# A change to a kernel

A Trainium2 kernel in Tile for eight cores. Each change is traced through the code before it is run; then its result is given, and at the end why.

## The inputs

From the reference program:

~~~python
kernel_name = 'mk_seq_preln_d2_jaxref_r8_156705'
~~~

The reference program's inputs, by name, type and shape, before any split over the cores:

~~~text
L0_attn_x: bfloat16 [2, 512, 512]
L0_attn_Wq: bfloat16 [512, 512]
L0_attn_Wk: bfloat16 [512, 128]
L0_attn_Wv: bfloat16 [512, 128]
L0_attn_Wo: bfloat16 [512, 512]
L0_ffn_w1q: bfloat16 [1376, 128]
L0_ffn_a1: bfloat16 [2, 512]
L0_ffn_b1: bfloat16 [1376, 2]
L0_ffn_w3q: bfloat16 [1376, 128]
L0_ffn_a3: bfloat16 [2, 512]
L0_ffn_b3: bfloat16 [1376, 2]
L0_ffn_w2q: bfloat16 [512, 344]
L0_ffn_a2: bfloat16 [2, 1376]
L0_ffn_b2: bfloat16 [512, 2]
L1_attn_wq: bfloat16 [512, 4096]
L1_attn_wk: bfloat16 [512, 1024]
L1_attn_wv: bfloat16 [512, 1024]
L1_attn_wo: bfloat16 [4096, 512]
L1_ffn_w_gate_up: bfloat16 [2752, 512]
L1_ffn_w_down: bfloat16 [512, 1376]
~~~

## The kernel

This version passes the check below.

~~~python
import numpy as np
import ml_dtypes
import concourse.bass as bass
from concourse import mybir
A = mybir.AluOpType
AF = mybir.ActivationFunctionType
BF = mybir.dt.bfloat16
F32 = mybir.dt.float32
NPBF = ml_dtypes.bfloat16
ALL8 = ("core_a", "core_b", "hbm")
GROUPS = [list(range(8))]
NEG = -1.0e30
EPS = 1e-5
KO = [0, 512, 896, 1152]
def input_shard_spec():
    return {
        "L0_attn_x": ("core_a", None, None),
        "L1_attn_wq": (None, ALL8),
        "L1_attn_wk": (None, ALL8),
        "L1_attn_wv": (None, ALL8),
        "L1_ffn_w_gate_up": (ALL8, None),
        "L1_ffn_w_down": (ALL8, None),
    }
def _tables():
    t = np.arange(512, dtype=np.float32)
    inv0 = (1.0 / 500000.0 ** (np.arange(0, 16, 2, dtype=np.float32) / 16)).astype(np.float32)
    f0 = t[:, None] * inv0[None, :]
    c0, s0 = np.cos(f0), np.sin(f0)
    rope0 = np.concatenate([c0, c0, s0, -s0], axis=1).astype(np.float32)
    HD = 128
    inv = 1.0 / 500000.0 ** (np.arange(0, HD, 2, dtype=np.float64) / HD)
    wl = 2.0 * np.pi / inv
    smooth = (1024 / wl - 1.0) / (4.0 - 1.0)
    sc = np.where(wl > 1024.0, inv / 8.0, inv)
    mid = (wl <= 1024.0) & (wl >= 256.0)
    sc = np.where(mid, (1 - smooth) * inv / 8.0 + smooth * inv, sc).astype(np.float32)
    f1 = sc[:, None] * t[None, :]
    cos1 = np.concatenate([np.cos(f1), np.cos(f1)], axis=0)
    sin1 = np.concatenate([np.sin(f1), -np.sin(f1)], axis=0)
    own = np.zeros((8, 128, 32), np.float32)
    msk = np.zeros((8, 128, 128), np.float32)
    for c in range(8):
        j = c % 4
        for i in range(4):
            for r in range(32):
                own[c, i * 32 + r] = rope0[i * 128 + 32 * j + r]
        for r in range(32):
            row = np.where(np.arange(128) > 32 * j + r, NEG, 0.0)
            for h in range(4):
                msk[c, h * 32 + r] = row
    mask1 = np.where(np.arange(128)[None, :] > np.arange(128)[:, None], NEG, 0.0)
    return dict(
        rope0=rope0,
        own=own.reshape(1024, 32),
        msk=msk.reshape(1024, 128).astype(NPBF),
        cs1=np.stack([cos1, sin1], axis=1).reshape(128, 1024).astype(NPBF),
        cst=np.concatenate([np.eye(128), np.kron(np.ones((4, 4)), np.eye(32)), mask1], axis=1).astype(NPBF),
    )
def kernel(tc, ins, outs):
    nc = tc.nc
    out = outs[0]
    T = _tables()
    d_rope0 = nc.inline_tensor(T["rope0"], name="rope0_tab")
    d_own = nc.inline_tensor(T["own"], name="own_tab")
    d_msk = nc.inline_tensor(T["msk"], name="msk_tab")
    d_cs1 = nc.inline_tensor(T["cs1"], name="cs1_tab")
    d_cst = nc.inline_tensor(T["cst"], name="cst_tab")
    x = ins["L0_attn_x"]
    from contextlib import ExitStack
    with ExitStack() as es:
        es.enter_context(nc.allow_low_precision(reason="bf16 operands, fp32 accumulation"))
        es.enter_context(nc.allow_non_contiguous_dma(reason="tiny lora factors"))
        P = es.enter_context(tc.sbuf_pool(name="persist", bufs=1))
        W = es.enter_context(tc.sbuf_pool(name="work", bufs=2))
        psA = es.enter_context(tc.psum_pool(name="psA", bufs=3))
        psB = es.enter_context(tc.psum_pool(name="psB", bufs=2))
        psC = es.enter_context(tc.psum_pool(name="psC", bufs=2))
        psP = es.enter_context(tc.psum_pool(name="psP", bufs=1))
        def pA():
            return psA.tile([128, 512], F32, name="pA")
        def pB():
            return psB.tile([128, 512], F32, name="pB")
        def pC():
            return psC.tile([128, 512], F32, name="pC")
        def pCb():
            return psC.tile([128, 1024], BF, name="pC")
        def pP():
            return psP.tile([128, 512], F32, name="pP")
        def pPb():
            return psP.tile([128, 1024], BF, name="pP")
        pid = nc.partition_id()
        offj = (pid % 4) * 32
        xb = P.tile([128, 4, 512], BF, name="xb", tag="e0")
        xo = P.tile([128, 512], BF, name="xo")
        cst = P.tile([128, 384], BF, name="cst")
        ident, A32, mask1 = cst[:, 0:128], cst[:, 128:256], cst[:, 256:384]
        for i in range(4):
            eng = nc.sync if i % 2 == 0 else nc.scalar
            eng.dma_start(out=xb[:, i, :], in_=x[0, i * 128 : (i + 1) * 128, :])
        nc.scalar.dma_start(out=cst[:], in_=d_cst[:])
        wkv = P.tile([128, 4, 256], BF, name="wkv")
        nc.sync.dma_start(out=wkv[:, :, 0:128], in_=ins["L0_attn_Wk"].rearrange("(c p) d -> p c d", p=128))
        nc.scalar.dma_start(out=wkv[:, :, 128:256], in_=ins["L0_attn_Wv"].rearrange("(c p) d -> p c d", p=128))
        rope0 = P.tile([128, 4, 32], F32, name="rope0")
        nc.sync.dma_start(out=rope0[:], in_=d_rope0.rearrange("(i p) f -> p i f", p=128))
        wq0 = P.tile([128, 4, 512], BF, name="wq0", tag="e2")
        nc.sync.dma_start(out=wq0[:], in_=ins["L0_attn_Wq"].rearrange("(c p) d -> p c d", p=128))
        ropeo = P.tile([128, 32], F32, name="ropeo")
        nc.gpsimd.dma_start(out=ropeo[:], in_=d_own[bass.ds(pid * 128, 128), :])
        mt0 = P.tile([128, 512], BF, name="mt0")
        maskB = mt0[:, 384:512]
        nc.gpsimd.dma_start(out=maskB, in_=d_msk[bass.ds(pid * 128, 128), :])
        wgu_s = P.tile([128, 3, 512], BF, name="wgu_s", tag="k3")
        wgu = ins["L1_ffn_w_gate_up"]
        nc.sync.dma_start(out=wgu_s[:, 0:2, :], in_=wgu[0:256, :].rearrange("(t p) d -> p t d", p=128))
        nc.sync.dma_start(out=wgu_s[0:88, 2, :], in_=wgu[256:344, :])
        wd_s = P.tile([64, 1376], BF, name="wd_s", tag="k4")
        nc.sync.dma_start(out=wd_s[:], in_=ins["L1_ffn_w_down"][:, :])
        w13 = P.tile([128, 2, 11, 128], BF, name="w13", tag="e5")
        for g, nm in enumerate(("L0_ffn_w1q", "L0_ffn_w3q")):
            nc.sync.dma_start(out=w13[:, g, 0:10, :], in_=ins[nm][0:1280, :].rearrange("(t p) d -> p t d", p=128))
            nc.sync.dma_start(out=w13[0:96, g, 10, :], in_=ins[nm][1280:1376, :])
        w2s = P.tile([128, 4, 344], BF, name="w2s")
        nc.sync.dma_start(out=w2s[:], in_=ins["L0_ffn_w2q"].rearrange("(t p) f -> p t f", p=128))
        wo0 = P.tile([128, 4, 512], BF, name="wo0", tag="e3")
        wo0v = ins["L0_attn_Wo"].rearrange("(k h d) n -> k h d n", k=8, h=4)
        for k in range(8):
            nc.sync.dma_start(out=wo0[16 * k : 16 * k + 16, :, :], in_=wo0v[k].rearrange("h d n -> d h n"))
        a13 = P.tile([4, 512], BF, name="a13")
        b13 = P.tile([4, 2, 1376], BF, name="b13", tag="e4")
        nc.gpsimd.memset(b13[:], 0.0)
        for g, (na, nb) in enumerate((("L0_ffn_a1", "L0_ffn_b1"), ("L0_ffn_a3", "L0_ffn_b3"))):
            nc.sync.dma_start(out=a13[2 * g : 2 * g + 2, :], in_=ins[na][:, :])
            nc.sync.dma_start(out=b13[2 * g : 2 * g + 2, g, :], in_=ins[nb].rearrange("f c -> c f"))
        a2s = P.tile([2, 1376], BF, name="a2s")
        b2t = P.tile([2, 512], BF, name="b2t")
        nc.sync.dma_start(out=a2s[:], in_=ins["L0_ffn_a2"][:, :])
        nc.sync.dma_start(out=b2t[:], in_=ins["L0_ffn_b2"].rearrange("f c -> c f"))
        wq1 = P.tile([128, 4, 512], BF, name="wq1")
        nc.sync.dma_start(out=wq1[:], in_=ins["L1_attn_wq"].rearrange("(c p) d -> p c d", p=128))
        wkv1 = P.tile([128, 4, 256], BF, name="wkv1")
        nc.sync.dma_start(out=wkv1[:, :, 0:128], in_=ins["L1_attn_wk"].rearrange("(c p) d -> p c d", p=128))
        nc.sync.dma_start(out=wkv1[:, :, 128:256], in_=ins["L1_attn_wv"].rearrange("(c p) d -> p c d", p=128))
        cs1 = P.tile([128, 2, 512], BF, name="cs1")
        nc.sync.dma_start(out=cs1[:], in_=d_cs1.rearrange("p (c t) -> p c t", c=2))
        wo1t = P.tile([128, 32, 512], BF, name="wo1t")
        wov = ins["L1_attn_wo"].rearrange("(h p) n -> p h n", p=128)
        def wo1(hd):
            return wo1t[:, hd, :]
        half = P.tile([128, 4], F32, name="half")
        nc.vector.memset(half[:], -0.5)
        Kp = P.tile([128, 4, 8, 32], BF, name="Kp", tag="k0")
        nc.vector.memset(Kp[:], 0.0)
        nc.vector.memset(Kp[:, :, :, 16:17], -1.0)
        Qp = P.tile([128, 2, 4, 4, 32], BF, name="Qp", tag="k1")
        nc.vector.memset(Qp[:], 0.0)
        mp = P.tile([128, 2, 4, 128], BF, name="mp", tag="k2")
        nc.gpsimd.memset(mp[:], 0.0)
        Va = P.tile([128, 4, 8, 17], BF, name="Va")
        nc.gpsimd.memset(Va[:, :, :, 16:17], 1.0)
        nc.gpsimd.memset(mt0[:, 0:384], 0.0)
        mt1 = P.tile([128, 512], BF, name="mt1")
        Va1 = P.tile([128, 2, 4, 128], BF, name="Va1")
        def layernorm(src, dst):
            st = W.tile([128, 6], F32, name="st", bufs=4)
            mv = W.tile([128, 2], F32, name="mv", bufs=4)
            rs = W.tile([128, 1], F32, name="rs", bufs=4)
            nc.vector.bn_stats(out=st[:], in_=src)
            nc.vector.bn_aggr(out=mv[:], in_=st[:])
            nc.vector.tensor_scalar(rs[:], mv[:, 1:2], EPS, None, op0=A.add)
            nc.gpsimd.tensor_tensor(rs[:], rs[:], half[:, 0:1], op=A.pow)
            nc.vector.tensor_scalar(dst, src, mv[:, 0:1], rs[:], op0=A.subtract, op1=A.mult)
        def transpose4(src, dst, eng):
            pt = pCb()
            for c in range(4):
                nc.tensor.transpose(pt[:, c * 128 : (c + 1) * 128], src[:, c * 128 : (c + 1) * 128], ident)
            pv = pt[:, 0:512].rearrange("p (c t) -> p c t", c=4)
            if eng == "v":
                nc.vector.tensor_copy(dst, pv)
            else:
                nc.scalar.copy(dst, pv)
        xT = P.tile([128, 4, 512], BF, name="xT", tag="e1")
        xoT = P.tile([128, 4, 128], BF, name="xoT")
        KT = [P.tile([128, 512], BF, name=f"KT{g}") for g in range(2)]
        QT = [P.tile([128, 4, 4, 32], BF, name=f"QT{g}") for g in range(2)]
        QTa = [P.tile([128, 4, 4, 32], BF, name=f"QTa{g}") for g in range(2)]
        mv0 = P.tile([128, 4, 2], F32, name="mv0")
        rs0 = P.tile([128, 4], F32, name="rs0")
        for i2 in range(2):
            for i in (2 * i2, 2 * i2 + 1):
                st = W.tile([128, 6], F32, name="st", bufs=4)
                nc.vector.bn_stats(out=st[:], in_=xb[:, i, :])
                nc.vector.bn_aggr(out=mv0[:, i, :], in_=st[:])
            i = 2 * i2
            nc.vector.tensor_scalar(rs0[:, i : i + 2], mv0[:, i : i + 2, 1], EPS, None, op0=A.add)
            nc.gpsimd.tensor_tensor(rs0[:, i : i + 2], rs0[:, i : i + 2], half[:, 0:2], op=A.pow)
        for i2 in range(2):
            kv = pA()
            for ii in range(2):
                i = 2 * i2 + ii
                xn = W.tile([128, 512], BF, name="xn", tag="xn", bufs=3)
                nc.vector.tensor_scalar(xn[:], xb[:, i, :], mv0[:, i, 0:1], rs0[:, i : i + 1], op0=A.subtract, op1=A.mult)
                transpose4(xn, xT[:, :, i * 128 : (i + 1) * 128], "s")
                for c in range(4):
                    nc.tensor.matmul(kv[:, ii * 256 : ii * 256 + 256], lhsT=xT[:, c, i * 128 : (i + 1) * 128], rhs=wkv[:, c, :], start=(c == 0), stop=(c == 3))
            kvv = kv[:].rearrange("p (i v k d) -> p i v k d", i=2, v=2, k=8)
            t1 = W.tile([128, 512], F32, name="rt1", tag="f32", bufs=4)
            t2 = W.tile([128, 512], F32, name="rt2", tag="f32", bufs=4)
            t1v = t1[:, 0:256].rearrange("p (i k d) -> p i k d", i=2, k=8)
            t2v = t2[:, 0:256].rearrange("p (i k d) -> p i k d", i=2, k=8)
            tab = rope0[:, 2 * i2 : 2 * i2 + 2, :]
            nc.vector.tensor_tensor(t1v, kvv[:, :, 0], tab[:, :, 0:16].unsqueeze(2).to_broadcast([128, 2, 8, 16]), op=A.mult)
            nc.vector.tensor_tensor(t2v, kvv[:, :, 0], tab[:, :, 16:32].unsqueeze(2).to_broadcast([128, 2, 8, 16]), op=A.mult)
            kd = Kp[:, 2 * i2 : 2 * i2 + 2]
            nc.vector.tensor_tensor(kd[..., 0:8], t1v[..., 0:8], t2v[..., 8:16], op=A.add)
            nc.vector.tensor_tensor(kd[..., 8:16], t1v[..., 8:16], t2v[..., 0:8], op=A.add)
            nc.scalar.copy(Va[:, 2 * i2 : 2 * i2 + 2, :, 0:16], kvv[:, :, 1])
        jv = nc.vector.snap((nc.vector.partition_id() % 4) * 32)
        for c in range(4):
            nc.vector.tensor_copy(
                xoT[:, c, :].rearrange("p (i r) -> p i r", i=4),
                xT[:, c, :].rearrange("p (i t) -> p i t", i=4)[:, :, bass.ds(jv, 32)],
            )
        qps = pA()
        for c in range(4):
            nc.tensor.matmul(qps[:], lhsT=xoT[:, c, :], rhs=wq0[:, c, :], start=(c == 0), stop=(c == 3))
        qv = qps[:].rearrange("p (n d) -> p n d", n=32)
        t1 = W.tile([128, 512], F32, name="rt1", tag="f32", bufs=4)
        t2 = W.tile([128, 512], F32, name="rt2", tag="f32", bufs=4)
        t1v = t1[:].rearrange("p (n d) -> p n d", n=32)
        t2v = t2[:].rearrange("p (n d) -> p n d", n=32)
        nc.vector.tensor_tensor(t1v, qv, ropeo[:, 0:16].unsqueeze(1).to_broadcast([128, 32, 16]), op=A.mult)
        nc.vector.tensor_tensor(t2v, qv, ropeo[:, 16:32].unsqueeze(1).to_broadcast([128, 32, 16]), op=A.mult)
        for g in range(2):
            qd = Qp[:, g].rearrange("p h s d -> p s h d")
            w1 = t1v[:, 16 * g : 16 * g + 16, :].rearrange("p (s h) d -> p s h d", h=4)
            w2 = t2v[:, 16 * g : 16 * g + 16, :].rearrange("p (s h) d -> p s h d", h=4)
            nc.vector.tensor_tensor(qd[..., 0:8], w1[..., 0:8], w2[..., 8:16], op=A.add)
            nc.vector.tensor_tensor(qd[..., 8:16], w1[..., 8:16], w2[..., 0:8], op=A.add)
        for i in range(4):
            nc.gpsimd.dma_start(out=xo[32 * i : 32 * i + 32, :], in_=x[0, bass.ds(offj + i * 128, 32), :])
        nc.gpsimd.memset(mt1[:, 0:384], 0.0)
        nc.gpsimd.tensor_copy(mt1[:, 384:512], mask1)
        for g in range(2):
            pt = pCb()
            for i in range(4):
                nc.tensor.transpose(pt[:, i * 128 : (i + 1) * 128], Kp[:, i, 4 * g : 4 * g + 4, :], ident)
            nc.scalar.copy(KT[g][:], pt[:, 0:512])
            pq = pCb()
            for h in range(4):
                nc.tensor.transpose(pq[:, h * 128 : (h + 1) * 128], Qp[:, g, h, :, :], ident)
            nc.vector.tensor_copy(
                QT[g][:].rearrange("p i h r -> p h i r"),
                pq[:, 0:512].rearrange("p (h i r) -> p h i r", h=4, i=4),
            )
        def gather(dst, src, pattern):
            with tc.collective(replica_groups=GROUPS, shared_outs=[dst], sems=1) as cc:
                (recv,) = cc.sems
                n = cc.remote_dma_broadcast_einops(dst, src, remote_sem=recv, repeat=pattern)
                cc.wait_inc(recv, n, acquire=[dst])
        cn = P.tile([128, 4, 8, 16], BF, name="cn")
        for g in range(2):
            for i in range(4):
                N = (i + 1) * 128
                for s in range(4):
                    sp = pA()
                    nc.tensor.matmul(sp[:, 0:N], lhsT=QT[g][32 * s : 32 * s + 32, i, :, :], rhs=KT[g][32 * s : 32 * s + 32, 0:N], start=True, stop=True)
                    scr = W.tile([128, 512], BF, name="scr")
                    nc.vector.tensor_tensor_reduce(
                        out=scr[:, 0:N], in0=sp[:, 0:N], in1=mt0[:, 512 - N : 512], scale=1.0, scalar=-3.0e38,
                        op0=A.add, op1=A.max, accum_out=mp[:, g, i, 32 * s + 16 : 32 * s + 17],
                    )
            pm = pCb()
            for i in range(4):
                nc.tensor.transpose(pm[:, i * 128 : (i + 1) * 128], mp[:, g, i, :], ident)
            nc.vector.tensor_tensor(
                QTa[g][:].rearrange("p i h r -> p (i h r)"), QT[g][:].rearrange("p i h r -> p (i h r)"), pm[:, 0:512], op=A.add
            )
        pre1 = P.tile([128, 4, 344], BF, name="pre1")
        for c2 in range(2):
            pw = pPb()
            for cc in range(2):
                c = c2 * 2 + cc
                for t, M in enumerate((128, 128, 88)):
                    o = cc * 344 + t * 128
                    nc.tensor.transpose(pw[:, o : o + M], wgu_s[0:M, t, c * 128 : (c + 1) * 128], ident[0:M, 0:M])
            nc.scalar.copy(pre1[:, 2 * c2 : 2 * c2 + 2, :], pw[:, 0:688].rearrange("p (c f) -> p c f", c=2))
        pre1d = P.tile([128, 11, 64], BF, name="pre1d")
        nc.gpsimd.memset(pre1d[:, 10, :], 0.0)
        pw = pPb()
        for it in range(11):
            M = min(128, 1376 - it * 128)
            nc.tensor.transpose(pw[0:M, it * 64 : it * 64 + 64], wd_s[:, it * 128 : it * 128 + M], ident[0:64, 0:64])
        nc.scalar.mul(pre1d[:, 0:10, :], pw[:, 0:640].rearrange("p (c f) -> p c f", f=64), 0.5)
        nc.scalar.mul(pre1d[0:96, 10, :], pw[0:96, 640:704], 0.5)
        Wgu1 = P.tile([128, 4, 2752], BF, name="Wgu1")
        Wd1 = P.tile([128, 11, 512], BF, name="Wd1")
        with tc.collective(replica_groups=GROUPS, shared_outs=[Wgu1[:], Wd1[:]], sems=2) as cc:
            r1, r2 = cc.sems
            n1 = cc.remote_dma_broadcast_einops(Wgu1[:], pre1[:], remote_sem=r1, repeat="R p c f -> S p c (R f)")
            n2 = cc.remote_dma_broadcast_einops(Wd1[:], pre1d[:], remote_sem=r2, repeat="R p c f -> S p c (R f)")
            cc.wait_inc(r1, n1, acquire=[Wgu1[:]])
            cc.wait_inc(r2, n2, acquire=[Wd1[:]])
        w1T = P.tile([128, 2, 1376], BF, name="w1T")
        for g in range(2):
            for lo, hi in ((0, 8), (8, 11)):
                pw = pPb()
                for it in range(lo, hi):
                    M = min(128, 1376 - it * 128)
                    nc.tensor.transpose(pw[:, (it - lo) * 128 : (it - lo) * 128 + M], w13[0:M, g, it, :], ident[0:M, 0:M])
                n = min(hi * 128, 1376) - lo * 128
                nc.scalar.copy(w1T[:, g, lo * 128 : lo * 128 + n], pw[:, 0:n])
        w2T = P.tile([128, 3, 512], BF, name="w2T")
        pw = pPb()
        for t in range(2):
            for k in range(4):
                nc.tensor.transpose(pw[:, t * 512 + k * 128 : t * 512 + k * 128 + 128], w2s[:, k, t * 128 : t * 128 + 128], ident)
        nc.scalar.mul(w2T[:, 0:2, :], pw[:].rearrange("p (t n) -> p t n", t=2), 0.5)
        pw = pPb()
        for k in range(4):
            nc.tensor.transpose(pw[0:88, k * 128 : k * 128 + 128], w2s[:, k, 256:344], ident)
        for c in range(4):
            nc.tensor.transpose(pw[:, 512 + 4 * c : 516 + 4 * c], a13[:, c * 128 : c * 128 + 128], ident[0:4, 0:4])
        for q in range(4):
            for t, M in enumerate((128, 128, 88)):
                o = 528 + (q * 3 + t) * 2
                nc.tensor.transpose(pw[0:M, o : o + 2], a2s[:, q * 344 + t * 128 : q * 344 + t * 128 + M], ident[0:2, 0:2])
        nc.scalar.mul(w2T[0:88, 2, :], pw[0:88, 0:512], 0.5)
        aT = P.tile([128, 4, 4], BF, name="aT")
        nc.vector.tensor_copy(aT[:], pw[:, 512:528].rearrange("p (c f) -> p c f", c=4))
        a2T = P.tile([128, 4, 3, 2], BF, name="a2T")
        a2v = pw[:, 528:552].rearrange("p (q t f) -> p q t f", q=4, t=3)
        nc.vector.tensor_copy(a2T[:, :, 0:2, :], a2v[:, :, 0:2, :])
        nc.vector.tensor_copy(a2T[0:88, :, 2, :], a2v[0:88, :, 2, :])
        nc.sync.dma_start(out=wo1t[:, 0:16, :], in_=wov[:, 0:16, :])
        nc.sync.dma_start(out=wo1t[:, 16:32, :], in_=wov[:, 16:32, :])
        for g in range(2):
            PTs = []
            for s in range(4):
                PT = W.tile([128, 1280], BF, name="PT0", tag="PT", bufs=4)
                PTs.append(PT)
            for kt in range(4):
                N = 512 - 128 * kt
                for s in range(4):
                    st = pB()
                    nc.tensor.matmul(st[:, 0:N], lhsT=KT[g][32 * s : 32 * s + 32, kt * 128 : (kt + 1) * 128],
                                     rhs=QTa[g][32 * s : 32 * s + 32, kt:4, :, :], start=True, stop=False)
                    nc.tensor.matmul(st[:, 0:128], lhsT=mt0[32 * s : 32 * s + 32, 384:512], rhs=A32[32 * s : 32 * s + 32, :], start=False, stop=True)
                    nc.scalar.activation(PTs[s][:, KO[kt] : KO[kt] + N], st[:, 0:N], AF.Exp, scale=0.25)
            cp = pC()
            for s in range(4):
                for i in range(4):
                    o = (s * 4 + i) * 17
                    for kt in range(i + 1):
                        nc.tensor.matmul(cp[:, o : o + 17], lhsT=PTs[s][:, KO[kt] + (i - kt) * 128 : KO[kt] + (i - kt + 1) * 128],
                                         rhs=Va[:, kt, 4 * g + s, :], start=(kt == 0), stop=(kt == i))
            cpv = cp[:, 0:272].rearrange("p (s i d) -> p s i d", s=4, i=4)
            rec = W.tile([128, 4, 4, 1], F32, name="rec0")
            nc.vector.reciprocal(rec[:], cpv[:, :, :, 16:17])
            for s in range(4):
                nc.vector.tensor_tensor(cn[:, :, 4 * g + s, :], cpv[:, s, :, 0:16], rec[:, s, :, :].to_broadcast([128, 4, 16]), op=A.mult)
        pt = pCb()
        for i in range(4):
            nc.tensor.transpose(pt[:, i * 128 : (i + 1) * 128], cn[:, i, :, :], ident)
        cT = P.tile([128, 4, 4, 32], BF, name="cT")
        nc.vector.tensor_copy(cT[:].rearrange("p h i r -> p i h r"), pt[:, 0:512].rearrange("p (i h r) -> p i h r", i=4, h=4))
        op = pC()
        for h in range(4):
            nc.tensor.matmul(op[:], lhsT=cT[:, h, :, :], rhs=wo0[:, h, :], start=(h == 0), stop=(h == 3))
        x1 = P.tile([128, 512], F32, name="x1")
        nc.vector.tensor_tensor(x1[:], op[:], xo[:], op=A.add)
        def ffn(xin, xout, Wg, Wu, Wd, tag):
            xn = W.tile([128, 512], BF, name="xn", tag="xn", bufs=3)
            layernorm(xin, xn[:])
            xnT = W.tile([128, 4, 128], BF, name="fxT")
            transpose4(xn, xnT[:], "v")
            hT = P.tile([128, 11, 128], BF, name="hT", tag="k4")
            for b0 in range(0, 11, 4):
                tiles = list(range(b0, min(b0 + 4, 11)))
                gp, up = pA(), pB()
                for it in tiles:
                    M = min(128, 1376 - it * 128)
                    o = (it - b0) * 128
                    for (ps, Wm) in ((gp, Wg), (up, Wu)):
                        for c in range(4):
                            nc.tensor.matmul(ps[0:M, o : o + 128], lhsT=Wm[:, c, it * 128 : it * 128 + M], rhs=xnT[:, c, :], start=(c == 0), stop=(c == 3))
                full = [it for it in tiles if it < 10]
                parts = [(128, 0, len(full) * 128, b0)]
                if 10 in tiles:
                    parts.append((96, len(full) * 128, len(full) * 128 + 128, 10))
                for (M, lo, hi, it0) in parts:
                    th = W.tile([128, 512], F32, name="th", tag="f32", bufs=4)
                    nc.scalar.activation(th[0:M, lo:hi], gp[0:M, lo:hi], AF.Tanh, scale=0.5)
                    tg = W.tile([128, 512], F32, name="tg", tag="f32", bufs=4)
                    nc.vector.scalar_tensor_tensor(tg[0:M, lo:hi], th[0:M, lo:hi], 1.0, gp[0:M, lo:hi], op0=A.add, op1=A.mult)
                    hv = hT[0:M, it0 : it0 + (hi - lo) // 128, :].rearrange("p a t -> p (a t)")
                    nc.vector.tensor_tensor(hv, tg[0:M, lo:hi], up[0:M, lo:hi], op=A.mult)
            yp = pC()
            for it in range(11):
                M = min(128, 1376 - it * 128)
                nc.tensor.matmul(yp[:], lhsT=hT[0:M, it, :], rhs=Wd[0:M, it, :], start=(it == 0), stop=(it == 10))
            nc.vector.tensor_tensor(xout, yp[:], xin, op=A.add)
        x2 = P.tile([128, 512], F32, name="x2", tag="k2")
        xn = W.tile([128, 512], BF, name="xn", tag="xn", bufs=3)
        layernorm(x1[:], xn[:])
        pt = pCb()
        for c in range(4):
            nc.tensor.transpose(pt[:, c * 128 : (c + 1) * 128], xn[:, c * 128 : (c + 1) * 128], ident)
        xnT = W.tile([128, 4, 128], BF, name="fxT")
        nc.vector.tensor_copy(xnT[:], pt[:, 0:512].rearrange("p (c t) -> p c t", c=4))
        px = pC()
        for c in range(4):
            nc.tensor.matmul(px[:, 0:128], lhsT=xn[:, c * 128 : (c + 1) * 128], rhs=ident, start=(c == 0), stop=(c == 3))
        xsT = P.tile([128, 128], BF, name="xsT")
        nc.scalar.copy(xsT[:], px[:, 0:128])
        pu = pC()
        for c in range(4):
            nc.tensor.matmul(pu[0:4, 0:128], lhsT=aT[:, c, :], rhs=xnT[:, c, :], start=(c == 0), stop=(c == 3))
        u4 = P.tile([4, 128], BF, name="u4")
        nc.scalar.mul(u4[:], pu[0:4, 0:128], 0.5)
        h0 = P.tile([128, 3, 4, 128], BF, name="h0", tag="k3")
        hs = P.tile([128, 3, 128], BF, name="hs")
        for t, M in enumerate((128, 128, 88)):
            gp, up = pA(), pB()
            for q in range(4):
                o = q * 344 + t * 128
                for g, ps in ((0, gp), (1, up)):
                    nc.tensor.matmul(ps[0:M, q * 128 : q * 128 + 128], lhsT=w1T[:, g, o : o + M], rhs=xsT[:], start=True, stop=False)
                    nc.tensor.matmul(ps[0:M, q * 128 : q * 128 + 128], lhsT=b13[:, g, o : o + M], rhs=u4[:], start=False, stop=True)
            th = W.tile([128, 512], F32, name="th", tag="f32", bufs=4)
            nc.scalar.activation(th[0:M, :], gp[0:M, :], AF.Tanh, scale=0.5)
            tg = W.tile([128, 512], F32, name="tg", tag="f32", bufs=4)
            nc.vector.scalar_tensor_tensor(tg[0:M, :], th[0:M, :], 1.0, gp[0:M, :], op0=A.add, op1=A.mult)
            nc.vector.tensor_tensor(h0[0:M, t].rearrange("p q n -> p (q n)"), tg[0:M, :], up[0:M, :], op=A.mult)
            ht = W.tile([128, 2, 128], BF, name="ht")
            nc.vector.tensor_tensor(ht[0:M], h0[0:M, t, 0:2, :], h0[0:M, t, 2:4, :], op=A.add)
            nc.vector.tensor_tensor(hs[0:M, t, :], ht[0:M, 0, :], ht[0:M, 1, :], op=A.add)
        pu = pC()
        for t, M in enumerate((128, 128, 88)):
            for q in range(4):
                nc.tensor.matmul(pu[0:2, 0:128], lhsT=a2T[0:M, q, t, :], rhs=h0[0:M, t, q, :], start=(t == 0 and q == 0), stop=(t == 2 and q == 3))
        u2 = P.tile([2, 128], BF, name="u2")
        nc.scalar.mul(u2[:], pu[0:2, 0:128], 0.25)
        yp = pC()
        for t, M in enumerate((128, 128, 88)):
            nc.tensor.matmul(yp[:], lhsT=hs[0:M, t, :], rhs=w2T[0:M, t, :], start=(t == 0), stop=False)
        nc.tensor.matmul(yp[:], lhsT=u2[:], rhs=b2t[:], start=False, stop=True)
        nc.vector.tensor_tensor(x2[:], yp[:], x1[:], op=A.add)
        xn = W.tile([128, 512], BF, name="xn", tag="xn", bufs=3)
        layernorm(x2[:], xn[:])
        xs = P.tile([128, 4, 128], BF, name="xs")
        transpose4(xn, xs[:], "v")
        xg = P.tile([128, 16, 8, 32], BF, name="xg", tag="xgfin")
        xsv = xs[:].rearrange("p c (i r) -> p (c i) r", r=32)
        with tc.collective(replica_groups=GROUPS, shared_outs=[xg[:]], sems=1) as cc:
            n = cc.remote_dma_broadcast_einops(xg[:, 0:8], xsv[:, 0:8], remote_sem=cc.sems[0], repeat="R p f r -> S p f R r")
            n += cc.remote_dma_broadcast_einops(xg[:, 8:16], xsv[:, 8:16], remote_sem=cc.sems[0], repeat="R p f r -> S p f R r")
            cc.wait_inc(cc.sems[0], n, acquire=[xg[:]])
        KT1 = P.tile([128, 2, 512], BF, name="KT1", tag="k0")
        QT1t = [P.tile([128, 2, 2, 512], BF, name=f"QT1_{q}", tag=f"e{1 + q}") for q in range(2)]
        QT1 = [QT1t[h // 2][:, h % 2] for h in range(4)]
        def xview(b, c):
            return xg[:, 4 * c : 4 * c + 4, 4 * b : 4 * b + 4, :]
        def proj_rope(wsl, b, dst):
            ps = pA()
            for c in range(4):
                nc.tensor.matmul(ps[:], lhsT=wsl(c), rhs=xview(b, c), start=(c == 0), stop=(c == 3))
            qb = W.tile([128, 512], BF, name="qb", bufs=3)
            nc.scalar.copy(qb[:], ps[:])
            t1 = W.tile([128, 512], BF, name="qt1", bufs=3)
            t2 = W.tile([128, 512], BF, name="qt2", bufs=3)
            nc.gpsimd.tensor_tensor(t1[:], qb[:], cs1[:, 0, :], op=A.mult)
            nc.vector.tensor_tensor(t2[0:64, :], qb[64:128, :], cs1[64:128, 1, :], op=A.mult)
            nc.vector.tensor_tensor(t2[64:128, :], qb[0:64, :], cs1[0:64, 1, :], op=A.mult)
            nc.vector.tensor_tensor(dst, t1[:], t2[:], op=A.add)
        sendt = [P.tile([128, 2, 8, 128], BF, name="send01", tag="e0"), P.tile([128, 2, 8, 128], BF, name="send23", tag="e4")]
        recvt = [P.tile([128, 2, 8, 128], BF, name="recv01", tag="e3"), P.tile([128, 2, 8, 128], BF, name="recv23", tag="e5")]
        send = [sendt[h // 2][:, h % 2] for h in range(4)]
        recv = [recvt[h // 2][:, h % 2] for h in range(4)]
        SC1 = float(1.0 / np.sqrt(128.0))
        for b in range(2):
            proj_rope(lambda c: wkv1[:, c, 0:128], b, KT1[:, b, :])
            vp = pB()
            for i in range(4):
                for c in range(4):
                    nc.tensor.matmul(vp[:, i * 128 : (i + 1) * 128], lhsT=xg[:, 4 * c + i, 4 * b : 4 * b + 4, :].rearrange("p R r -> p (R r)"), rhs=wkv1[:, c, 128:256], start=(c == 0), stop=(c == 3))
            nc.scalar.copy(Va1[:, b], vp[:].rearrange("p (i d) -> p i d", i=4))
        for h in range(4):
            for b in range(2):
                proj_rope(lambda c: wq1[:, c, h * 128 : (h + 1) * 128], b, QT1[h][:, b, :])
        wop = pP()
        def wo_part(h):
            for c in range(8):
                nc.tensor.matmul(wop[:], lhsT=recv[h][:, c, :], rhs=wo1(4 * c + h), start=(h == 0 and c == 0), stop=(h == 3 and c == 7))
        with tc.collective(replica_groups=GROUPS, shared_outs=recv, sems=4) as cc:
            for h in range(4):
                for b in range(2):
                    nm = W.tile([128, 4], F32, name="nm", bufs=3)
                    ls = W.tile([128, 4], F32, name="ls", bufs=3)
                    PT = W.tile([128, 4, 512], BF, name="PT1", tag="PT", bufs=4)
                    for qt in range(4):
                        N = (qt + 1) * 128
                        sp = pA()
                        nc.tensor.matmul(sp[:, 0:N], lhsT=QT1[h][:, b, qt * 128 : (qt + 1) * 128], rhs=KT1[:, b, 0:N], start=True, stop=True)
                        sm = W.tile([128, 512], F32, name="sm", tag="f32", bufs=4)
                        nc.vector.tensor_tensor_reduce(
                            out=sm[:, 0:N], in0=sp[:, 0:N], in1=mt1[:, 512 - N : 512], scale=-SC1, scalar=3.0e38,
                            op0=A.add, op1=A.min, accum_out=nm[:, qt : qt + 1],
                        )
                        pe = W.tile([128, 512], BF, name="pe", tag="xn", bufs=3)
                        nc.scalar.activation(pe[:, 0:N], sm[:, 0:N], AF.Exp, scale=-1.0, bias=nm[:, qt : qt + 1], accum_out=ls[:, qt : qt + 1])
                        nc.vector.reciprocal(ls[:, qt : qt + 1], ls[:, qt : qt + 1])
                        dg = W.tile([128, 128], BF, name="dg", bufs=3)
                        nc.gpsimd.tensor_scalar(dg[:], ident, ls[:, qt : qt + 1], None, op0=A.mult)
                        pt = pB()
                        for kt in range(qt + 1):
                            nc.tensor.matmul(pt[:, kt * 128 : kt * 128 + 128], lhsT=pe[:, kt * 128 : kt * 128 + 128], rhs=dg[:], start=True, stop=True)
                        dst = PT[:, 0 : qt + 1, qt * 128 : qt * 128 + 128]
                        src = pt[:, 0:N].rearrange("p (k q) -> p k q", q=128)
                        if qt < 3:
                            nc.vector.tensor_copy(dst, src)
                        else:
                            nc.scalar.copy(dst, src)
                    cp = pC()
                    for kt in range(4):
                        nc.tensor.matmul(cp[:, kt * 128 : 512], lhsT=Va1[:, b, kt, :], rhs=PT[:, kt, kt * 128 : 512], start=(kt == 0), stop=(kt == 3))
                    nc.scalar.copy(
                        send[h][:, 4 * b : 4 * b + 4, :].rearrange("p j (i r) -> p i j r", i=4),
                        cp[:].rearrange("p (i j r) -> p i j r", i=4, j=4),
                    )
                n = cc.remote_dma_broadcast_einops(recv[h], send[h], remote_sem=cc.sems[h], rearrange="R p S f -> S p R f")
                cc.wait_inc(cc.sems[h], n, acquire=[recv[h]])
                if h > 0:
                    wo_part(h - 1)
        wo_part(3)
        op = wop
        x3 = P.tile([128, 512], F32, name="x3", tag="k1")
        nc.vector.tensor_tensor(x3[:], op[:], x2[:], op=A.add)
        xf = P.tile([128, 512], BF, name="xf")
        ffn(x3[:], xf[:], Wgu1[:, :, 0:1376], Wgu1[:, :, 1376:2752], Wd1, "f1")
        fin = P.tile([128, 8, 512], BF, name="fin", tag="xgfin")
        gather(fin[:], xf[:], "R p f -> S p R f")
        outv = out[:, :, :].rearrange("b (i j r) d -> i r b j d", i=4, j=4)
        for i in range(4):
            for b in range(2):
                nc.sync.dma_start(out=outv[i, :, b], in_=fin[32 * i : 32 * i + 32, 4 * b : 4 * b + 4, :])
~~~

## The check

Each version is built for the chip and then run in the instruction-level simulator with its race detector on. The run must end, and the outputs must be finite and agree with the reference within bounds. A version can fail by a data race, a semaphore race, a deadlock, NaN or inf, wrong values, a read of memory that it has not written, or a refusal by the build. The simulator fills memory that was never written with NaN and refuses most reads of bytes that still belong to an earlier tile. Tile gives a tile its slot at its first write; tiles of one tag take their slots in the order in which the code first writes them, while other ready work may be reordered; a deadlock over slots is found when the kernel is built. The race detector takes semaphore waits and drains, with what follows from them, as order. Queue order serves between TensorE's matmuls and transposes, except in the row-tile case below; on another engine it does not order a compute instruction's write after an earlier compute instruction's read, whatever the distance. It also counts as data races, when nothing orders them, two engines on one PSUM bank and 32-partition quadrant, reads included; two matmuls from different row tiles of one tiling mode into one bank and quadrant; and two Pool instructions in which different Q7 cores both read or both write the same 16 partitions, the cores being counted from each operand's start partition. A wait on an engine's compute instruction covers its earlier compute instructions. Most reads of SBUF or PSUM bytes last written under another tensor's name are refused, padding included.

## Change 1, to the kernel above

~~~diff
--- before.py
+++ after.py
@@ -89,7 +89,6 @@
         def pPb():
             return psP.tile([128, 1024], BF, name="pP")
         pid = nc.partition_id()
-        offj = (pid % 4) * 32
         xb = P.tile([128, 4, 512], BF, name="xb", tag="e0")
         xo = P.tile([128, 512], BF, name="xo")
         cst = P.tile([128, 384], BF, name="cst")
@@ -122,20 +121,21 @@
             nc.sync.dma_start(out=w13[0:96, g, 10, :], in_=ins[nm][1280:1376, :])
         w2s = P.tile([128, 4, 344], BF, name="w2s")
         nc.sync.dma_start(out=w2s[:], in_=ins["L0_ffn_w2q"].rearrange("(t p) f -> p t f", p=128))
+        offs = nc.sync.snap((nc.sync.partition_id() % 4) * 32)
+        for i in range(4):
+            nc.sync.dma_start(out=xo[32 * i : 32 * i + 32, :], in_=x[0, bass.ds(offs + i * 128, 32), :])
         wo0 = P.tile([128, 4, 512], BF, name="wo0", tag="e3")
         wo0v = ins["L0_attn_Wo"].rearrange("(k h d) n -> k h d n", k=8, h=4)
         for k in range(8):
             nc.sync.dma_start(out=wo0[16 * k : 16 * k + 16, :, :], in_=wo0v[k].rearrange("h d n -> d h n"))
         a13 = P.tile([4, 512], BF, name="a13")
-        b13 = P.tile([4, 2, 1376], BF, name="b13", tag="e4")
-        nc.gpsimd.memset(b13[:], 0.0)
         for g, (na, nb) in enumerate((("L0_ffn_a1", "L0_ffn_b1"), ("L0_ffn_a3", "L0_ffn_b3"))):
             nc.sync.dma_start(out=a13[2 * g : 2 * g + 2, :], in_=ins[na][:, :])
-            nc.sync.dma_start(out=b13[2 * g : 2 * g + 2, g, :], in_=ins[nb].rearrange("f c -> c f"))
         a2s = P.tile([2, 1376], BF, name="a2s")
-        b2t = P.tile([2, 512], BF, name="b2t")
+        b2t = P.tile([128, 512], BF, name="b2t")
+        nc.vector.memset(b2t[:], 0.0)
         nc.sync.dma_start(out=a2s[:], in_=ins["L0_ffn_a2"][:, :])
-        nc.sync.dma_start(out=b2t[:], in_=ins["L0_ffn_b2"].rearrange("f c -> c f"))
+        nc.sync.dma_start(out=b2t[0:2, :], in_=ins["L0_ffn_b2"].rearrange("f c -> c f"))
         wq1 = P.tile([128, 4, 512], BF, name="wq1")
         nc.sync.dma_start(out=wq1[:], in_=ins["L1_attn_wq"].rearrange("(c p) d -> p c d", p=128))
         wkv1 = P.tile([128, 4, 256], BF, name="wkv1")
@@ -179,6 +179,13 @@
                 nc.vector.tensor_copy(dst, pv)
             else:
                 nc.scalar.copy(dst, pv)
+        def warm(n, lhsT, rhs):
+            wf = psP.tile([128, 512], F32, name="pP")
+            for _ in range(n):
+                nc.tensor.matmul(wf[:], lhsT=lhsT, rhs=rhs, start=True, stop=True)
+        zt = P.tile([128, 512], BF, name="zt", tag="e4")
+        nc.vector.memset(zt[:], 0.0)
+        warm(18, zt[:, 0:128], zt[:])
         xT = P.tile([128, 4, 512], BF, name="xT", tag="e1")
         xoT = P.tile([128, 4, 128], BF, name="xoT")
         KT = [P.tile([128, 512], BF, name=f"KT{g}") for g in range(2)]
@@ -198,7 +205,7 @@
             kv = pA()
             for ii in range(2):
                 i = 2 * i2 + ii
-                xn = W.tile([128, 512], BF, name="xn", tag="xn", bufs=3)
+                xn = W.tile([128, 512], BF, name="xn", tag="xn", bufs=5)
                 nc.vector.tensor_scalar(xn[:], xb[:, i, :], mv0[:, i, 0:1], rs0[:, i : i + 1], op0=A.subtract, op1=A.mult)
                 transpose4(xn, xT[:, :, i * 128 : (i + 1) * 128], "s")
                 for c in range(4):
@@ -212,8 +219,8 @@
             nc.vector.tensor_tensor(t1v, kvv[:, :, 0], tab[:, :, 0:16].unsqueeze(2).to_broadcast([128, 2, 8, 16]), op=A.mult)
             nc.vector.tensor_tensor(t2v, kvv[:, :, 0], tab[:, :, 16:32].unsqueeze(2).to_broadcast([128, 2, 8, 16]), op=A.mult)
             kd = Kp[:, 2 * i2 : 2 * i2 + 2]
-            nc.vector.tensor_tensor(kd[..., 0:8], t1v[..., 0:8], t2v[..., 8:16], op=A.add)
-            nc.vector.tensor_tensor(kd[..., 8:16], t1v[..., 8:16], t2v[..., 0:8], op=A.add)
+            nc.gpsimd.tensor_tensor(kd[..., 0:8], t1v[..., 0:8], t2v[..., 8:16], op=A.add)
+            nc.gpsimd.tensor_tensor(kd[..., 8:16], t1v[..., 8:16], t2v[..., 0:8], op=A.add)
             nc.scalar.copy(Va[:, 2 * i2 : 2 * i2 + 2, :, 0:16], kvv[:, :, 1])
         jv = nc.vector.snap((nc.vector.partition_id() % 4) * 32)
         for c in range(4):
@@ -237,8 +244,14 @@
             w2 = t2v[:, 16 * g : 16 * g + 16, :].rearrange("p (s h) d -> p s h d", h=4)
             nc.vector.tensor_tensor(qd[..., 0:8], w1[..., 0:8], w2[..., 8:16], op=A.add)
             nc.vector.tensor_tensor(qd[..., 8:16], w1[..., 8:16], w2[..., 0:8], op=A.add)
-        for i in range(4):
-            nc.gpsimd.dma_start(out=xo[32 * i : 32 * i + 32, :], in_=x[0, bass.ds(offj + i * 128, 32), :])
+        b13 = P.tile([128, 2, 1376], BF, name="b13", tag="e0")
+        nc.gpsimd.memset(b13[:], 0.0)
+        for g, nb in enumerate(("L0_ffn_b1", "L0_ffn_b3")):
+            nc.sync.dma_start(out=b13[2 * g : 2 * g + 2, g, :], in_=ins[nb].rearrange("f c -> c f"))
+        u4 = P.tile([128, 128], BF, name="u4")
+        u2 = P.tile([128, 128], BF, name="u2")
+        nc.gpsimd.memset(u4[:], 0.0)
+        nc.gpsimd.memset(u2[:], 0.0)
         nc.gpsimd.memset(mt1[:, 0:384], 0.0)
         nc.gpsimd.tensor_copy(mt1[:, 384:512], mask1)
         for g in range(2):
@@ -342,7 +355,7 @@
             for kt in range(4):
                 N = 512 - 128 * kt
                 for s in range(4):
-                    st = pB()
+                    st = pA() if g == 1 and s % 2 == 0 else pB()
                     nc.tensor.matmul(st[:, 0:N], lhsT=KT[g][32 * s : 32 * s + 32, kt * 128 : (kt + 1) * 128],
                                      rhs=QTa[g][32 * s : 32 * s + 32, kt:4, :, :], start=True, stop=False)
                     nc.tensor.matmul(st[:, 0:128], lhsT=mt0[32 * s : 32 * s + 32, 384:512], rhs=A32[32 * s : 32 * s + 32, :], start=False, stop=True)
@@ -367,10 +380,11 @@
         op = pC()
         for h in range(4):
             nc.tensor.matmul(op[:], lhsT=cT[:, h, :, :], rhs=wo0[:, h, :], start=(h == 0), stop=(h == 3))
+        warm(7, wo0[:, 0, 0:128], cT[:])
         x1 = P.tile([128, 512], F32, name="x1")
         nc.vector.tensor_tensor(x1[:], op[:], xo[:], op=A.add)
         def ffn(xin, xout, Wg, Wu, Wd, tag):
-            xn = W.tile([128, 512], BF, name="xn", tag="xn", bufs=3)
+            xn = W.tile([128, 512], BF, name="xn", tag="xn", bufs=5)
             layernorm(xin, xn[:])
             xnT = W.tile([128, 4, 128], BF, name="fxT")
             transpose4(xn, xnT[:], "v")
@@ -401,7 +415,7 @@
                 nc.tensor.matmul(yp[:], lhsT=hT[0:M, it, :], rhs=Wd[0:M, it, :], start=(it == 0), stop=(it == 10))
             nc.vector.tensor_tensor(xout, yp[:], xin, op=A.add)
         x2 = P.tile([128, 512], F32, name="x2", tag="k2")
-        xn = W.tile([128, 512], BF, name="xn", tag="xn", bufs=3)
+        xn = W.tile([128, 512], BF, name="xn", tag="xn", bufs=5)
         layernorm(x1[:], xn[:])
         pt = pCb()
         for c in range(4):
@@ -416,8 +430,7 @@
         pu = pC()
         for c in range(4):
             nc.tensor.matmul(pu[0:4, 0:128], lhsT=aT[:, c, :], rhs=xnT[:, c, :], start=(c == 0), stop=(c == 3))
-        u4 = P.tile([4, 128], BF, name="u4")
-        nc.scalar.mul(u4[:], pu[0:4, 0:128], 0.5)
+        nc.scalar.mul(u4[0:4, :], pu[0:4, 0:128], 0.5)
         h0 = P.tile([128, 3, 4, 128], BF, name="h0", tag="k3")
         hs = P.tile([128, 3, 128], BF, name="hs")
         for t, M in enumerate((128, 128, 88)):
@@ -439,14 +452,13 @@
         for t, M in enumerate((128, 128, 88)):
             for q in range(4):
                 nc.tensor.matmul(pu[0:2, 0:128], lhsT=a2T[0:M, q, t, :], rhs=h0[0:M, t, q, :], start=(t == 0 and q == 0), stop=(t == 2 and q == 3))
-        u2 = P.tile([2, 128], BF, name="u2")
-        nc.scalar.mul(u2[:], pu[0:2, 0:128], 0.25)
+        nc.scalar.mul(u2[0:2, :], pu[0:2, 0:128], 0.25)
         yp = pC()
         for t, M in enumerate((128, 128, 88)):
             nc.tensor.matmul(yp[:], lhsT=hs[0:M, t, :], rhs=w2T[0:M, t, :], start=(t == 0), stop=False)
         nc.tensor.matmul(yp[:], lhsT=u2[:], rhs=b2t[:], start=False, stop=True)
         nc.vector.tensor_tensor(x2[:], yp[:], x1[:], op=A.add)
-        xn = W.tile([128, 512], BF, name="xn", tag="xn", bufs=3)
+        xn = W.tile([128, 512], BF, name="xn", tag="xn", bufs=5)
         layernorm(x2[:], xn[:])
         xs = P.tile([128, 4, 128], BF, name="xs")
         transpose4(xn, xs[:], "v")
@@ -465,7 +477,7 @@
             ps = pA()
             for c in range(4):
                 nc.tensor.matmul(ps[:], lhsT=wsl(c), rhs=xview(b, c), start=(c == 0), stop=(c == 3))
-            qb = W.tile([128, 512], BF, name="qb", bufs=3)
+            qb = W.tile([128, 512], BF, name="qb", tag="qb", bufs=3)
             nc.scalar.copy(qb[:], ps[:])
             t1 = W.tile([128, 512], BF, name="qt1", bufs=3)
             t2 = W.tile([128, 512], BF, name="qt2", bufs=3)
@@ -485,14 +497,14 @@
                 for c in range(4):
                     nc.tensor.matmul(vp[:, i * 128 : (i + 1) * 128], lhsT=xg[:, 4 * c + i, 4 * b : 4 * b + 4, :].rearrange("p R r -> p (R r)"), rhs=wkv1[:, c, 128:256], start=(c == 0), stop=(c == 3))
             nc.scalar.copy(Va1[:, b], vp[:].rearrange("p (i d) -> p i d", i=4))
-        for h in range(4):
-            for b in range(2):
-                proj_rope(lambda c: wq1[:, c, h * 128 : (h + 1) * 128], b, QT1[h][:, b, :])
         wop = pP()
         def wo_part(h):
             for c in range(8):
                 nc.tensor.matmul(wop[:], lhsT=recv[h][:, c, :], rhs=wo1(4 * c + h), start=(h == 0 and c == 0), stop=(h == 3 and c == 7))
         with tc.collective(replica_groups=GROUPS, shared_outs=recv, sems=4) as cc:
+            for h in range(4):
+                for b in range(2):
+                    proj_rope(lambda c: wq1[:, c, h * 128 : (h + 1) * 128], b, QT1[h][:, b, :])
             for h in range(4):
                 for b in range(2):
                     nm = W.tile([128, 4], F32, name="nm", bufs=3)
@@ -507,26 +519,32 @@
                             out=sm[:, 0:N], in0=sp[:, 0:N], in1=mt1[:, 512 - N : 512], scale=-SC1, scalar=3.0e38,
                             op0=A.add, op1=A.min, accum_out=nm[:, qt : qt + 1],
                         )
-                        pe = W.tile([128, 512], BF, name="pe", tag="xn", bufs=3)
+                        pe = W.tile([128, 512], BF, name="pe", tag="xn", bufs=5)
                         nc.scalar.activation(pe[:, 0:N], sm[:, 0:N], AF.Exp, scale=-1.0, bias=nm[:, qt : qt + 1], accum_out=ls[:, qt : qt + 1])
-                        nc.vector.reciprocal(ls[:, qt : qt + 1], ls[:, qt : qt + 1])
-                        dg = W.tile([128, 128], BF, name="dg", bufs=3)
-                        nc.gpsimd.tensor_scalar(dg[:], ident, ls[:, qt : qt + 1], None, op0=A.mult)
-                        pt = pB()
+                        pt = psB.tile([128, 1024], BF, name="pB")
                         for kt in range(qt + 1):
-                            nc.tensor.matmul(pt[:, kt * 128 : kt * 128 + 128], lhsT=pe[:, kt * 128 : kt * 128 + 128], rhs=dg[:], start=True, stop=True)
+                            nc.tensor.transpose(pt[:, kt * 128 : kt * 128 + 128], pe[:, kt * 128 : kt * 128 + 128], ident)
                         dst = PT[:, 0 : qt + 1, qt * 128 : qt * 128 + 128]
                         src = pt[:, 0:N].rearrange("p (k q) -> p k q", q=128)
-                        if qt < 3:
+                        if qt < 2:
                             nc.vector.tensor_copy(dst, src)
                         else:
                             nc.scalar.copy(dst, src)
+                    rc = W.tile([128, 4], BF, name="rc")
+                    nc.vector.reciprocal(rc[:], ls[:])
+                    rb = pCb()
+                    for qt in range(4):
+                        nc.tensor.transpose(rb[:, qt * 128 : qt * 128 + 128], rc[:, qt : qt + 1].to_broadcast([128, 128]), ident)
+                    rbs = W.tile([128, 512], BF, name="rbs", tag="qb", bufs=3)
+                    nc.vector.tensor_copy(rbs[:], rb[:, 0:512])
                     cp = pC()
                     for kt in range(4):
                         nc.tensor.matmul(cp[:, kt * 128 : 512], lhsT=Va1[:, b, kt, :], rhs=PT[:, kt, kt * 128 : 512], start=(kt == 0), stop=(kt == 3))
-                    nc.scalar.copy(
+                    nc.vector.tensor_tensor(
                         send[h][:, 4 * b : 4 * b + 4, :].rearrange("p j (i r) -> p i j r", i=4),
                         cp[:].rearrange("p (i j r) -> p i j r", i=4, j=4),
+                        rbs[:].rearrange("p (i j r) -> p i j r", i=4, j=4),
+                        op=A.mult,
                     )
                 n = cc.remote_dma_broadcast_einops(recv[h], send[h], remote_sem=cc.sems[h], rearrange="R p S f -> S p R f")
                 cc.wait_inc(cc.sems[h], n, acquire=[recv[h]])
~~~

### Trace

1. The diff in order.
 - `offj` is dropped; the `xo` loads move from Pool to SP with `offs`.
 - `b13` grows to 128 partitions, moves from tag e4 to e0, and is filled later.
 - `b2t`, `u4` and `u2` grow to 128 partitions with zero fills.
 - `warm` and `zt` (tag e4) are new; `warm` writes psP's bank.
 - Tag xn goes from 3 to 5 slots.
 - The K rope adds move to Pool.
 - Half of `st` for g=1 comes from psA.
 - `warm(7, ...)` follows the Wo matmuls.
 - The Q projections move inside the last collective.
 - `dg` goes. `pe` is transposed unnormalised, and `rc`, `rb` and `rbs` scale the result at `send`.

2. `xo`. SP computes `(partition_id % 4) * 32`, so rows i*128 + 32j to +32 are copied: core 5 has j=1, giving rows 32, 160, 288 and 416. These are the rows that the Pool loads took. No cast appears, since `xb` is already loaded from the same `x` by SP into BF. The four writes fill partitions 0–127, and the only reader is the `x1` add. `offj` has no user left.

3. Tag e0 now runs `xb`, `b13`, `send01`. Can the Pool memset of `b13` overwrite `xb` too early? The last `xb` readers are the four `tensor_scalar` normalisations, written earlier; `b13`'s first write waits for their release. They need neither `b13` nor anything behind it, so there is no cycle. `b13` is then read in the L0 FFN, before `send01` is written. Tag e4 runs `zt`, `send23`; `zt` is read only by the first warm.

4. Low-rank matmuls with K=128. `b13[:]` is zeroed over all 128 partitions under its own name, then g=0 fills partitions 0–1 of plane 0 and g=1 fills 2–3 of plane 1. `u4` is zeroed by Pool, and ScalarE writes only `u4[0:4, :]`. Rows 4–127 therefore contribute 0×0, with no stale bytes. For t=2, q=3, o=1288 and M=88, so columns end at 1376, the width. `u2` and `b2t` have the same form: both zeroed, then rows 0:2 written. The sum is unchanged and finite.

5. `warm(18)`: `zt` is set to zero, M=128, N=512 fp32, one 2 KiB bank. The tile uses psP's name `pP`, the same as the passing `pP` and `pPb` tiles, so the bank count stays 3+2+2+1 = 8. No reader exists. The next `pPb` transposes are also TensorE, whose program order serves; their K values of 128, 88 and 64 all start at row 0. `warm(7)` reads `wo0` and the 512-column `cT`, both written by then. The preceding `pw` readers must finish before the slot is given, and `wop` follows. `wo0` leaves e3 before `recv01` arrives. No circular need is found.

6. K rope on Pool. `t1v` and `t2v` are SBUF fp32 work tiles and `kd` is SBUF, so no PSUM operand reaches Pool. All operands start at partition 0 and span 128, so each core keeps its own 16 partitions. The vector memset of `Kp` and the later transposes are ordered by tile dependencies.

7. `st` for g=1: s=0 and 2 take psA (3 slots), s=1 and 3 take psB (2). Could two row tiles meet in one bank? For kt=0, s=0 and s=2 use different psA slots; kt=1, s=0 takes the third; kt=1, s=2 returns to the first slot. That write waits for the Exp that read it, which itself waited for both row-tile-0 matmuls. psB is closed the same way: s=1, s=3, then s=1 after its Exp. The last trip, kt=3, writes 128 columns by the same rule.

8. Q projections inside the collective: they write `QT1` (tags e1 and e2; `xT` and `wq0` are finished) and read `xg` and `wq1`. No `recv` byte is touched, and no semaphore increment or wait count changes. Every `QT1[h]` write still precedes its score matmul.

9. The transposed probabilities. `pt` is a [128,1024] bf16 tile named `pB`, 2 KiB. A bf16 transpose writes its input dtype, with even runs on aligned words, as the Trainium skill's PSUM page requires. For qt=0, one block; qt=2, three; qt=3, four blocks, 1 KiB. `pe[:, 0:N]` is exactly what the Exp wrote. PT block kt receives columns for qt ≥ kt, and the value matmul reads `kt*128 : 512`: all written.

10. Normalisation. Is 1/sum applied on the right axis? `cp` has d on partitions and queries on columns. `rc[:, qt:qt+1]` holds one value per query partition; its step-0 broadcast transposed gives `rb[d, qt*128+q] = rc[q, qt]`, the same on each d. The column matches. All four `ls` columns are written by `accum_out` before `nc.vector.reciprocal(rc[:], ls[:])`. The rounding to bf16 matches the removed `dg`; leaving `pe` at most 1 keeps the values finite.

11. Operands of the final multiply: `cp` is its only PSUM input, `rbs` is SBUF, and the output is SBUF. The Trainium skill's PSUM page allows one PSUM tensor input on VectorE, so this is legal. The (i j r) splits agree on all three. `rb` and `cp` take the two psC slots in order; `rb` is released by the copy to `rbs`, which needs no `cp`. The step-0 transpose input lies inside `rc`; the Trainium skill does not forbid that step, and its weight-load range includes 0.

12. Space per partition. Persistent tiles before: about 166,976 B (`wo1t` 32,768, `Wgu1` 22,016, `Wd1` 11,264 and the rest). Work tiles: 43,456 B (PT 16,384, f32 8,192, scr 2,048, xn 3,072, qb/qt1/qt2 9,216, dg 768, others 3,776). Total 210,432. Changes: xn +2,048, dg −768, `rc` +64 padded, e0 +1,408, e4 −1,408 (`send23` needs 4,096). The result is 211,776 B against about 208 KiB, leaving about 1,200 B. `rbs` shares qb's three slots and adds nothing.

13. Weighing. No unordered access, unwritten byte or changed count was found. The riskiest new accesses are the broadcast transpose of `rc`, closed by `nc.vector.reciprocal(rc[:], ls[:])` filling all four columns, and the narrow space margin, closed by the byte sum. The remaining doubt is a builder check on the step-0 operand or space outside the printed tiles. The forecast is that it passes.

Verdict before the run: it passes the check (chance of passing: 83 in 100).

### Result

The version passed the check.

## Why change 1 passed

A near version deadlocked:

~~~text
concourse.bass_interp.DeadlockException: Deadlock detected!
Tile zt_195 (needed by I-196, InstMemset from kernel.py::187) is waiting for a slot of tag 'k4' of pool 'persist' (bufs=1); all of that tag's slots are held by wd_s_141.
If the tiles on a line above must be live at the same time, raise bufs= for their tag or give some of them another tag.
Core 0, ins I-198, InstMatmult from kernel.py::185 deadlocked waiting for instruction I-196, InstMemset from kernel.py::187 to complete in instruction I-198
Core 0, ins I-199, InstMatmult from kernel.py::185 deadlocked waiting for instruction I-196, InstMemset from kernel.py::187 to complete in instruction I-199
[cut]
~~~

From that version to this one:

~~~diff
--- before.py
+++ after.py
@@ -184,5 +184,5 @@
             for _ in range(n):
                 nc.tensor.matmul(wf[:], lhsT=lhsT, rhs=rhs, start=True, stop=True)
-        zt = P.tile([128, 512], BF, name="zt", tag="k4")
+        zt = P.tile([128, 512], BF, name="zt", tag="e4")
         nc.vector.memset(zt[:], 0.0)
         warm(18, zt[:, 0:128], zt[:])
@@ -248,5 +248,5 @@
         nc.gpsimd.memset(b13[:], 0.0)
         for g, nb in enumerate(("L0_ffn_b1", "L0_ffn_b3")):
-            nc.gpsimd.dma_start(out=b13[2 * g : 2 * g + 2, g, :], in_=ins[nb].rearrange("f c -> c f"))
+            nc.sync.dma_start(out=b13[2 * g : 2 * g + 2, g, :], in_=ins[nb].rearrange("f c -> c f"))
         u4 = P.tile([128, 128], BF, name="u4")
         u2 = P.tile([128, 128], BF, name="u2")
~~~

The change could most easily have broken at the new `zt` tile, whose `warm(18, zt[:, 0:128], zt[:])` stands ahead of every other psP tile in the code. Rule, from the check and the message: a tile takes its slot at its first write, a one-slot tag gives it only when the earlier tile is released, and tiles of one tag are first written in code order.

In the near version `zt` carried tag k4, whose single slot `wd_s` held. The message says so: `zt_195` waits for k4, "held by wd_s_141", and the warm matmuls I-198 and I-199 wait for memset I-196. `wd_s` is released only after its transposes into `pw`, and `pw` comes from `pPb()`, named "pP" like `wf`, in a pool with `bufs=1`. So `pw` must follow `wf`, `wf` needs `zt`, and `zt` needs `wd_s` gone. The message is cut, so the psP part of this ring is likely, read from the code.

With `tag="e4"` the ring is open. The change moves `b13` to e0, so `zt` is the first tile of e4 and its memset waits for nobody. The next tile there, `send23`, is written long after the first warm has read `zt`.

On a chip. No chip run of this version is shown, and a pass in the simulator leaves that open.

The trace in hindsight. The forecast was right. Steps 3 and 5 decided it: step 3 lists e4 as "`zt`, `send23`" and step 5 finds no circular need. Neither follows the chain through psP's single slot, on which a wrong tag would have deadlocked, so the risk is closed only in part.

Step 1 is false in "inside the last collective": the projections move into the one with `shared_outs=recv`, and `gather(fin[:], xf[:], ...)` opens another after it.

The space sum of step 12 recounts to the byte: 166,976 + 43,456 = 210,432, then 211,776. The result settles the two doubts of step 13 for the checker: the builder takes the step-0 transpose operand, and the kernel fits.

To carry over. When an early filler tile is put on a shared one-slot tag, check that no earlier tile holds that slot and that the holder's last readers do not need, through another one-slot pool, the filler's own consumer to finish first.
